# A change to a kernel

A Trainium2 kernel in raw Bass. Each change is traced through the code before it is run; then its result is given, and at the end why.

## The inputs

From the reference program:

~~~python
kernel_name = 'mk_gnn_preln_d2_gnn_r16_832a70'
~~~

The reference program's inputs, by name, type and shape:

~~~text
x: float32 [1250, 512]
src: int32 [21250]
dst: int32 [21250]
L0_gnn_W: float32 [512, 512]
L0_gnn_b_w: float32 [512]
L0_gnn_a: float32 [1024]
L0_gnn_b_a: float32 []
L1_gnn_gate_W: float32 [512, 4]
L1_gnn_gate_b: float32 [4]
L1_gnn_Wl: float32 [4, 2, 512, 512]
L1_gnn_bl: float32 [4, 2, 512]
L1_gnn_Wr: float32 [4, 2, 512, 512]
~~~

## The kernel

This version passes the check below. Parts that the changes do not touch are left out, as marked.

~~~python
from contextlib import ExitStack
import concourse.bass as bass
from concourse import mybir
F32 = mybir.dt.float32
F32R = mybir.dt.float32r
BF16 = mybir.dt.bfloat16
F16 = mybir.dt.float16
I32 = mybir.dt.int32
ALU = mybir.AluOpType
ACT = mybir.ActivationFunctionType
AX = mybir.AxisListType
class Signal:
    def __init__(self, sem, start=0):
        self.sem, self.start = sem, start
    def __call__(self, base, k=0, R=0):
        return self.sem, base + (self.start + k - R)
def gnn_kernel(nc, x, src, dst, W0, b_w, a_vec, b_a, gate_W, gate_b, Wl, bl, Wr, out):
    N, D = x.shape
    E = src.shape[0]
    NE = Wl.shape[0]
    P = 125
    T = N // P
    KC = D // 128
# ... lines 24 to 32 left out
    RA = 5
    Q = 2 * P
# ... lines 35 to 41 stand in the diff
    x_v = x.rearrange("(t p) d -> p t d", p=P)
    out_v = out.rearrange("(t p) d -> p t d", p=P)
    ctx = ExitStack()
    with ctx:
        base = ctx.enter_context(nc.sbuf_tensor("arena", [128, 212800], mybir.dt.uint8))
        origin = 16512
        def at(name, shape, dt, offset):
            return nc.alloc_sbuf_tensor_at(name, shape, dt, offset=origin + offset)
        R1, R2, R3, R4, R5 = 50016, 90976, 130976, 170976, 191456
        o5 = [R5]
        def keep(name, shape, dt):
            size = 1
            for n in shape[1:]:
                size *= n
            size *= 2 if dt in (F16, BF16) else 4
            t = at(name, shape, dt, o5[0])
            o5[0] += (size + 31) // 32 * 32
            return t
        rest = keep("rest", [P, T, 250], F32R)
# ... lines 61 to 67 stand in the diff
        x_stats = keep("x_stats", [P, T, 6], F32)
        x_mv = keep("x_mv", [P, T, 2], F32)
        std = keep("std", [P, T], F32)
        rstd = keep("rstd", [P, T], F32)
# ... lines 72 to 79 left out
        lg = keep("lg", [P, T, NE], F32)
        lg_s = keep("lg_s", [P, T, NE], F32)
        lg_e = keep("lg_e", [P, T, NE], F32)
        lg_m = keep("lg_m", [P, T], F32)
# ... lines 84 to 95 stand in the diff
        nat_lo = at("nat_lo", [P, T, D], F32R, R1 + 20480)
        xs = at("xs", [P, T, D], F32, R4)
        e_i = at("e_i", [HR, 4, P], I32, 0)
# ... lines 99 to 161 left out
        c_nat = at("c_nat", [P, 2, N], F32, R3 + 20000)
        slots = at("slots", [128, 2, 18432], F32R, 0)
        HE, W2 = slots[0:P, 0, 0:T * 1024], slots[:, 0, T * 1024:]
        HE, W2 = (HE.rearrange("p (t d) -> p t d", t=T), W2.rearrange("p (c d) -> p c d", c=2 * KC))
        W1_at = (73728, 187360)
        W1 = [at(f"W1_{k}", [128, KC, 1024], F32R, o) for k, o in enumerate(W1_at)]
        raw = at("raw", [128, KC, D], F32, R4)
        he_t = at("he_t", [P, 4, D], F32, R4 + 8192)
# ... lines 170 to 185 left out
        tile_f = route("tile_f", [P, NT + 1], F32)
# ... lines 187 to 196 left out
        n_e = route("n_e", [P, NE], F32)
        nt_e = route("nt_e", [P, NE], F32)
        end_e = route("end_e", [P, NE], F32)
        base_e = route("base_e", [P, NE], F32)
# ... lines 201 to 231 stand in the diff
            "he_out w2_out")
        t_out = signals("t_out0 t_out1 t_out2 t_out3")
# ... lines 234 to 247 stand in the diff
             "rows_ready rows_turned cols_ready spans_ready spans_spread n_ready n_summed tab_f_ready "
             "tab_turned tab_ready offset_p_ready onehot_p_ready")
        column_ready, step_ready, more_ready, batch_done, flag_ready = signals(
# ... lines 251 to 299 left out
        def f32(ap):
            return ap.bitcast(F32)
        def i32(ap):
            return ap.bitcast(I32)
        GROUPS = [range(0, 4), range(4, 7), range(7, T)]
        NGR = len(GROUPS)
# ... lines 306 to 311 stand in the diff
        def bank_of(x, g, t):
            return (x * NGR + g) % 2 * 4 + t - GROUPS[g][0]
        def cut_number(x, k):
# ... lines 315 to 321 stand in the diff
                             v.rearrange("(h r e) -> r h e", h=2, r=HR)).then_inc(edges_in.sem, 16)
            sp.dma_start(xs[:], x_v).then_inc(x_in.sem, 16)
            sp.dma_start(W0_f[:], W0.rearrange("(c k) d -> k c d", k=128)).then_inc(w0_in.sem, 16)
            sp.dma_start(bw_b[:], b_w.partition_broadcast(P)).then_inc(vec_in.sem, 16)
            sp.dma_start(a_b[:].rearrange("p a d -> p (a d)"), a_vec.partition_broadcast(P)).then_inc(vec_in.sem, 16)
            sp.dma_start(ba_c[:], b_a.partition_broadcast(P)).then_inc(vec_in.sem, 16)
            sp.dma_start(gb_b[:], gate_b.partition_broadcast(P)).then_inc(vec_in.sem, 16)
# ... lines 329 to 332 left out
            sp.dma_start(gw_f[:], gate_W.rearrange("(c k) e -> k c e", k=128)).then_inc(gw_in.sem, 16)
# ... lines 334 to 359 stand in the diff
            for x in range(NE):
# ... lines 361 to 405 stand in the diff
            step = [0]
            def link(ins):
                step[0] += 1
                ins.then_inc(pool_step.sem, 1)
                pool.wait_ge(*pool_step(step[0]))
            for s in (hw_lo_ready, pl_ready, summed, ag_lo_ready):
                pool.sem_inc(s.sem, s.start)
# ... lines 413 to 432 left out
            for k in range(SL):
                c = slice(HR + k * HR // SL, HR + (k + 1) * HR // SL)
                g.tensor_tensor(onehot_p[:, c, :], iota_p[:].unsqueeze(1).broadcast_to([P, HR // SL, P]),
                                e_pg[:, 0, c].unsqueeze(2).broadcast_to([P, HR // SL, P]),
                                ALU.subtract).then_inc(offset_p_ready.sem, 1)
            pool.wait_ge(*w0_hi_ready(1))
            g.tensor_tensor(W0_lo[:], W0_f[:], f32(W0_hi[:]), ALU.subtract).then_inc(w0_lo_ready.sem, 1)
            with pool.Fori(0, T) as t:
                pool.wait_ge(*hw_f_ready(t, 1))
                for k, prod in enumerate((prod_dst, prod_src)):
                    pool.wait_ge(*dots_ready(t * 2, k + 1, 2))
                    g.tensor_tensor(prod[:], hw_f[:], a_b[:, k, :], ALU.mult).then_inc(prod_ready.sem, 1)
                pool.wait_ge(*hw_hi_ready(t, 1))
                g.tensor_tensor(nat_lo[:, bass.ds(t, 1), :].rearrange("p o d -> p (o d)"), hw_f[:],
                                f32(nat_hi[:, bass.ds(t, 1), :].rearrange("p o d -> p (o d)")),
                                ALU.subtract).then_inc(hw_lo_ready.sem, 1)
            with pool.Fori(0, QN) as q:
                for s in range(T):
                    pool.wait_ge(*ph_ready(q * T, s + 1))
                    pool.wait_ge(*p_used(q * T, s + 1, RA))
                    g.tensor_tensor(p_lo[:, s % RA, :], p_f[:, s % RA, :], f32(p_hi[:, s % RA, :]),
                                    ALU.subtract).then_inc(pl_ready.sem, 1)
                    if s == 1:
                        pool.wait_ge(*den_done(q, 1, 1))
                        g.tensor_tensor(p_sum[:], p_f[:, 0, :], p_f[:, 1, :], ALU.add).then_inc(summed.sem, 1)
                    elif s > 1:
                        pool.wait_ge(*summed(q * (T - 1), s - 1))
                        g.tensor_tensor(p_sum[:], p_sum[:], p_f[:, s % RA, :], ALU.add).then_inc(summed.sem, 1)
            for t in range(T):
                pool.wait_ge(*h2_hi_ready(t + 1))
                g.tensor_tensor(nat_lo[:, t, :], h2_f[:, t % RA, :], f32(nat_hi[:, t, :]),
                                ALU.subtract).then_inc(h2_lo_ready.sem, 1)
            def cut_rest(q):
                apart(pool)
                pool.wait_ge(*ag_done(q * KC))
                pool.dma_start(rest_raw[:], ct_d[:, :, bass.ds(q * Q, Q)]).then_inc(rest_in.sem, 16)
                pool.wait_ge(*rest_in(q * 16, 16))
                g.tensor_tensor(rest[:], rest_raw[:], f32(CT_hi[:, :, bass.ds(q * Q, Q)]),
                                ALU.subtract).then_inc(rest_ready.sem, 1)
            beyond = counts_beyond(pool)
# ... lines 473 to 479 stand in the diff
                for c in range(KC):
                    pool.wait_ge(*ag_hi_ready(q * KC, c + 1))
                    g.tensor_tensor(agT_lo[:, c, bass.ds(q * Q, Q)], ag_f[:, c % 2, :],
                                    f32(agT_hi[:, c, bass.ds(q * Q, Q)]), ALU.subtract).then_inc(ag_lo_ready.sem, 1)
            pool.wait_ge(*ag_done(QN * KC))
# ... lines 485 to 488 left out
            g.tensor_copy(tile_f[:], tile_i[:]).then_inc(marks_ready.sem, 1)
# ... lines 490 to 492 left out
            for e in range(NE):
                last = g.memset(first_e[:, e:e + 1], float(e * N))
# ... lines 495 to 501 stand in the diff
            for k in range(2):
                for t in range(T):
                    g.indirect_dma_start(rec_d, bass.IndirectOffsetOnAxis(ap=place_i[k][:, t:t + 1], axis=0),
                                         fields[k][:, t, :], None).then_inc(fields_out.sem, 16)
            pool.wait_ge(*fields_out(16 * 2 * T))
            pool.dma_start(rec[:], rows).then_inc(rec_in.sem, 16)
# ... lines 508 to 511 left out
            def gather_counts(i):
                gather(crow[i % 2][:], c_d, i, 0, crow_in[i % 2])
            def gather_hidden(i):
# ... lines 515 to 529 stand in the diff
                if i + 2 < NT:
                    pool.wait_ge(*crow_turned(3 * (i + 1)))
                    gather_counts(i + 2)
# ... lines 533 to 543 stand in the diff
        def _(act):
            a = nc.scalar
            def copy(o, i):
                return a.activation(o, i, ACT.Copy)
            for s in (window_out, dots_ready, ze_ready, ph_ready):
                act.sem_inc(s.sem, s.start)
            act.wait_ge(*rows_turned(1))
            copy(e_pg[:].rearrange("p a c -> p (a c)"), ps[0:P, 7, 0:2 * NCH]).then_inc(cols_ready.sem, 1)
            act.wait_ge(*w0_in(16))
            copy(W0_hi[:], W0_f[:]).then_inc(w0_hi_ready.sem, 1)
# ... lines 554 to 556 left out
            def norm(t):
                a.activation(h_f[:], xs[:, bass.ds(t, 1), :].rearrange("p o d -> p (o d)"), ACT.Relu,
                             bias=shift[:, bass.ds(t, 1)], scale=rstd[:, bass.ds(t, 1)]).then_inc(h_ready.sem, 1)
            def product_parts(t):
                apart(act)
                act.wait_ge(*hw_f_ready(t, 1))
                copy(nat_hi[:, bass.ds(t, 1), :].rearrange("p o d -> p (o d)"), hw_f[:]).then_inc(hw_hi_ready.sem, 1)
# ... lines 564 to 568 left out
            def tile_and_batch(b, first, last):
                act.wait_ge(*turned(b, 1))
                act.wait_ge(*hw_done(b, 1, 1))
                copy(hT_hi[:], ps[:, 5, 0:KC * P].rearrange("p (c n) -> p c n", n=P)).then_inc(hT_hi_ready.sem, 1)
# ... lines 573 to 587 left out
            for k, n in enumerate(SPREAD):
                act.wait_ge(*sd_spread(k + 1))
                copy(row[0:P, 4 * k * P:(4 * k + n) * P], ps[0:P, SPREAD_BANKS[k], 0:n * P]).then_inc(row_ready.sem, 1)
            with act.Fori(0, QN) as q:
                for s in range(T + 2):
# ... lines 593 to 596 left out
                    if s >= 2:
# ... lines 598 to 601 left out
                        copy(p_hi[:, u % RA, :], p_f[:, u % RA, :]).then_inc(ph_ready.sem, 1)
                    if s >= T + 2 - 6:
                        r = s - (T + 2 - 6)
# ... lines 605 to 611 stand in the diff
            copy(gw_hi[:], gw_f[:]).then_inc(gw_hi_ready.sem, 1)
# ... lines 613 to 615 left out
            for s in range(T + 1):
                if s < T:
# ... lines 618 to 620 left out
                    a.activation(h2_f[:, s % RA, :], xs[:, s, :], ACT.Relu, bias=shift[:, s:s + 1],
                                 scale=rstd[:, s:s + 1]).then_inc(h2_ready.sem, 1)
                if s >= 1:
                    t = s - 1
                    act.wait_ge(*h2_ready(t + 1))
                    copy(nat_hi[:, t, :], h2_f[:, t % RA, :]).then_inc(h2_hi_ready.sem, 1)
                    act.wait_ge(*turned2(t + 1))
                    copy(h2T_hi[:, :, t * P:(t + 1) * P], ps[:, TURN[t % 4], 0:KC * P].rearrange(
# ... lines 629 to 639 stand in the diff
                if k == 0:
# ... lines 641 to 643 left out
                elif x > 0:
                    act.wait_ge(*w2_out(16 * x))
                for c in range(KC):
                    hi = W1[k][:, c, 0:D] if k < 2 else W2[:, (k - 2) * KC + c, 0:D]
                    copy(hi, raw[:, c, :]).then_inc(w_hi_ready.sem, 1)
            def hidden(x, g):
# ... lines 650 to 674 stand in the diff
                if i > 0:
                    act.wait_ge(*acc_ready(i))
# ... lines 677 to 686 stand in the diff
                    turned_high(i)
# ... lines 688 to 694 left out
        def _(dve):
            v = nc.vector
            step = [0]
            def link(ins):
                step[0] += 1
                ins.then_inc(dve_step.sem, 1)
                dve.wait_ge(*dve_step(step[0]))
            for s in (hT_lo_ready, hw_f_ready, pf_ready, x2_ready, inv_row_ready, ag_f_ready):
                dve.sem_inc(s.sem, s.start)
# ... lines 704 to 710 left out
            v.scalar_tensor_tensor(e_g[:], e_dst, float(T), e_t[:], ALU.mult, ALU.add).then_inc(rows_ready.sem, 1)
# ... lines 712 to 731 left out
            v.tensor_scalar(tab_f[:, 1:2], tab_f[:, 1:2], -1.0, None, ALU.add).then_inc(n_ready.sem, 1)
# ... lines 733 to 737 left out
            v.tensor_scalar(flag_i[:, 0:1], fl_f[:, 1:2], EXACT, None, ALU.is_gt).then_inc(flag_ready.sem, 1)
# ... lines 739 to 838 left out
            def weights(q, before):
                for s in range(T + 3):
# ... lines 841 to 843 left out
                    if 1 <= s <= T:
# ... lines 845 to 847 left out
                        v.scalar_tensor_tensor(z_l[:, u % RA, :], z_c[:, u % RA, :], SLOPE, z_c[:, u % RA, :],
                                               ALU.mult, ALU.max).then_inc(zl_ready.sem, 1)
# ... lines 850 to 867 left out
            v.tensor_tensor(gw_lo[:], gw_f[:], f32(gw_hi[:]), ALU.subtract).then_inc(gw_lo_ready.sem, 1)
# ... lines 869 to 871 left out
            for s in range(T + 1):
                if s < T:
                    v.tensor_copy(CT_hi[:, s, :], CT[:, s, :]).then_inc(ct_hi_ready.sem, 1)
                    dve.wait_ge(*h2T_hi_ready(s + 1))
                    v.tensor_tensor(h2T_lo[:, :, s * P:(s + 1) * P], ps[:, TURN[s % 4], 0:KC * P].rearrange(
                        "p (c n) -> p c n", n=P), f32(h2T_hi[:, :, s * P:(s + 1) * P]),
                                    ALU.subtract).then_inc(h2T_lo_ready.sem, 1)
# ... lines 879 to 887 left out
            v.tensor_tensor(lg_s[:], lg[:], over_experts(lg_m[:]), ALU.subtract).then_inc(lg_s_ready.sem, 1)
            with dve.Fori(0, QN) as q:
# ... lines 890 to 894 left out
                v.reciprocal(row[:, bass.ds(q * Q, Q)], row[:, bass.ds(q * Q, Q)]).then_inc(inv_row_ready.sem, 1)
# ... lines 896 to 901 left out
            def cut_low(x, k):
                for c in range(KC):
                    w = W1[k][:, c, :] if k < 2 else W2[:, (k - 2) * KC + c, :]
                    dve.wait_ge(*w_hi_ready(KC * cut_number(x, k) + c + 1))
# ... lines 906 to 912 stand in the diff
                                            accum_out=inv_deg[:, t:t + 1]))
            dve.sem_inc(inv_deg_ready.sem, 1)
            dve.wait_ge(*lg_e_ready(1))
            link(v.tensor_reduce(lg_m[:], lg_e[:], AX.X, ALU.add))
# ... lines 917 to 929 left out
            def hidden(x, g):
                def pre(t):
# ... lines 932 to 938 stand in the diff
                def low(t):
                    n = x * T + t
                    dve.wait_ge(*he_hi_ready(n + 1))
                    v.scalar_tensor_tensor(HE[:, t, D:], he_t[:, n % 4, :], 0.0, f32(HE[:, t, 0:D]), ALU.max,
                                           ALU.subtract).then_inc(he_lo_ready.sem, 1)
# ... lines 944 to 952 left out
            def places():
# ... lines 954 to 958 left out
                link(v.memset(base_e[:, 0:1], 0.0))
                for t in range(1, T):
                    link(v.tensor_tensor(place[:, t, :], place[:, t - 1, :], total[:, t - 1, :], ALU.add))
# ... lines 962 to 972 stand in the diff
                dve.wait_ge(*marks_ready(5))
                link(v.tensor_scalar(tile_e[:], tile_f[0:1, 0:NT], end_e[0:1, 0:1], None, ALU.is_ge))
                for e in range(1, NE - 1):
# ... lines 976 to 986 stand in the diff
                    link(v.tensor_tensor(nth[:, :, e], nth[:, :, e - 1], mask[:, :, e], ALU.add))
                for k in range(2):
                    link(v.scalar_tensor_tensor(picked[:], nth[:], float(k + 1), mask[:], ALU.is_equal, ALU.mult))
                    v.tensor_tensor(prod[0][:], picked[:], place[:], ALU.mult)
# ... lines 991 to 1006 left out
            def counts_in(i):
                if i > 0:
# ... lines 1009 to 1023 stand in the diff
                    cut_low(x, 1)
# ... lines 1025 to 1034 left out
                    cut_low(x + 1, 0)
                hidden(x, 2)
# ... lines 1037 to 1054 stand in the diff
                dve.wait_ge(*tg_ready(i + 1))
# ... lines 1056 to 1062 stand in the diff
                if i == 0:
                    counts_in(1)
# ... lines 1065 to 1073 left out
        def _(pe):
            mm = nc.tensor.matmul
            for s in (step_used, more_used, hw_done, p_used, den_done, ag_done, tiles_done):
                pe.sem_inc(s.sem, s.start)
# ... lines 1078 to 1222 left out
            pe.wait_ge(*ag_f_ready(QN * KC))
            pe.wait_ge(*ag_hi_ready(QN * KC))
            pe.wait_ge(*ag_lo_ready(QN * KC))
            def half(x, g, t, k):
# ... lines 1227 to 1233 left out
                for c in range(KC):
                    if g == 0 and t == 0:
                        pe.wait_ge(*w_lo_ready(KC * cut_number(x, k) + c + 1))
# ... lines 1237 to 1239 left out
            def turn_rows(i):
# ... lines 1241 to 1243 left out
                    with pe.If(beyond):
                        pe.wait_ge(*ctl_ready(3 * i))
# ... lines 1246 to 1253 stand in the diff
                    for t in tiles:
                        last = half(x, g, t, 0)
# ... lines 1256 to 1267 left out
            pe.wait_ge(*table_ready(1))
            def slot_of(i):
# ... lines 1270 to 1277 stand in the diff
            def turn_hidden(i):
                pe.wait_ge(*hrow_in[i % 4](16 * (i // 4 + 1)))
# ... lines 1280 to 1290 stand in the diff
                    pe.wait_ge(*pre_ready((NE - 1) * T + GROUPS[-1][0] + 1))
                    pe.wait_ge(*he_lo_ready((NE - 1) * T + 1))
                else:
                    pe.wait_ge(*agn_ready(i))
# ... lines 1295 to 1311 left out
            def turn_means(i):
                pe.wait_ge(*agn_ready(i + 1))
                if i > 0:
                    pe.wait_ge(*aggT_lo_ready(i))
# ... lines 1316 to 1326 stand in the diff
                elif i == 0:
                    pe.wait_ge(*pre_ready((NE - 1) * T + GROUPS[-1][2] + 1))
                for j, (here, (hi, lo)) in enumerate(((heT_lo_ready, heT), (aggT_lo_ready, aggT))):
# ... lines 1330 to 1334 left out
                last.then_inc(tiles_done.sem, 1)
            for i in range(NT):
                k, he_here, w2_here = slot_of(i)
# ... lines 1338 to 1365 left out
~~~

## The check

Each version is built for the chip and then run in the instruction-level simulator with its race detector on. The run must end, and the outputs must be finite and agree with the reference within bounds. A version can fail by a data race, a semaphore race, a deadlock, NaN or inf, wrong values, a read of memory that it has not written, or a refusal by the build. The simulator fills memory that was never written with NaN and refuses most reads of bytes that still belong to an earlier tile.

## Change 1, to the kernel above

~~~diff
--- before.py
+++ after.py
@@ -35,7 +35,8 @@
     SLOPE, EPS = 0.2, 1e-5
     EXP_MAX = 88.7
     EXACT = 4096.0
-    NT = (2 * N - NE) // P + NE
+    S = 128
+    NT = (2 * N - NE) // S + NE
     LE = (1, 2, 3, 0)
     assert N == T * P and D == KC * 128 and E == NCH * P and NCH == 2 * HR == NG * G
     assert N == NW * W and NW == T * BW and WT <= 512 and NE == 4
@@ -61,7 +62,7 @@
         rest_raw = at("rest_raw", [P, T, 250], F32, R5)
         prod_src = at("prod_src", [P, D], F32, o5[0])
         ag_f = keep("ag_f", [128, 2, Q], F32)
-        o5[0] = row_at = R5 + 12320
+        o5[0] = row_at = R5 + 12288
         row = keep("row", [128, N], F32)
         ident = keep("ident", [128, 128], F32)
         ones = keep("ones", [P, 128], F32)
@@ -84,12 +85,11 @@
         lg_r = keep("lg_r", [P, T], F32)
         rank = keep("rank", [P, T, NE], F32)
         cmp = keep("cmp", [P, T], F32)
-        tab_t = keep("tab_t", [1, NT, 4], I32)
-        tab_l = keep("tab_l", [1, 2], I32)
+        tab_t = keep("tab_t", [1, NT + 1, 5], I32)
         rec_at = o5[0]
         ones_r = keep("ones_r", [P, 128], F32R)
-        rec = at("rec", [P, NT, 8], F32, rec_at)
-        assert rec_at + NT * 32 <= 212800
+        rec = at("rec", [S, NT, 8], F32, rec_at)
+        assert rec_at + NT * 32 <= 212832
         CT = at("CT", [P, T, N], F32, 0)
         CT_hi = at("CT_hi", [P, T, N], F32R, 0)
         nat_hi = at("nat_hi", [P, T, D], F32R, R1)
@@ -201,31 +201,32 @@
         tile_e = route("tile_e", [1, NT], F32)
         tile_h = route("tile_h", [1, NT], F32)
         assert o6[0] <= 40960
-        crow = [at(f"crow_{k}", [P, N], F32, 147456 + 5024 * k) for k in range(2)]
-        CTs = at("CTs", [P, T, P], F32R, 157504)
-        hrow = [at(f"hrow_{k}", [P, D], F32, 162528 + 2048 * k) for k in range(4)]
-        assert 162528 + 4 * 2048 <= R4
-        b2_b = at("b2_b", [P, NE, D], F32, R4)
-        acc = [at(f"acc_{k}", [P, D], F32, 179168 + 2048 * k) for k in range(2)]
-        agn = at("agn", [P, D], F32, 200384)
-        tm = at("tm", [P, D], F32, 185312)
-        CTl = at("CTl", [P, T, P], F32R, 187360)
-        tg = at("tg", [P, D], F32, 183264)
-        heT_b, aggT_b = (at(n, [128, 2, KC, P], F32R, 192384 + 4000 * k) for k, n in enumerate(("heT", "aggT")))
+        crow = [at(f"crow_{k}", [S, N], F32, 147456 + 5024 * k) for k in range(2)]
+        CTs = at("CTs", [P, T, S], F32R, 157504)
+        hrow = [at(f"hrow_{k}", [S, D], F32, 162624 + 2048 * k) for k in range(4)]
+        assert 162624 + 4 * 2048 <= R4
+        b2_b = at("b2_b", [S, NE, D], F32, R4)
+        acc = [at(f"acc_{k}", [S, D], F32, 179168 + 2048 * k) for k in range(2)]
+        tg = at("tg", [S, D], F32, 183264)
+        tm = at("tm", [S, D], F32, 185312)
+        CTl = at("CTl", [P, T, S], F32R, 187360)
+        heT_b, aggT_b = (at(n, [128, 2, KC, S], F32R, 192480 + 4096 * k) for k, n in enumerate(("heT", "aggT")))
+        agn = at("agn", [S, D], F32, 200672)
+        assert 200672 + 2048 <= row_at
         heT, aggT = ([b[:, k] for k in range(2)] for b in (heT_b, aggT_b))
         ct_d = nc.dram_tensor("ct_d", [P, T, N], F32).ap()
         c_d = nc.dram_tensor("c_d", [N, N], F32).ap()
-        he_d = nc.dram_tensor("he_d", [NE, P, T, 1024], F32).ap()
-        w2_d = nc.dram_tensor("w2_d", [NE, 128, 2 * KC, 1024], F32).ap()
+        he_d = nc.dram_tensor("he_d", [NE, T, P, 1024], F32).ap()
+        w2_d = nc.dram_tensor("w2_d", [NE, 2 * KC, 128, 1024], F32).ap()
         t_d = nc.dram_tensor("t_d", [NE, P, T, D], F32).ap()
-        rec_d = nc.dram_tensor("rec_d", [NT * P, 8], F32).ap()
+        rec_d = nc.dram_tensor("rec_d", [NT * S, 8], F32).ap()
         ps = ctx.enter_context(nc.psum_tensor("ps", [128, 8, 512], F32))
         def signals(names, start=0):
             return [Signal(ctx.enter_context(nc.semaphore(n)), start) for n in names.split()]
         edges_in, x_in, w0_in, vec_in, gw_in, ct_out, x2_out, rest_in = signals(
             "edges_in x_in w0_in vec_in gw_in ct_out x2_out rest_in")
         c_turned, c_nat_ready = signals("c_turned c_nat_ready")
-        (c_out,) = signals("c_out", 32)
+        (c_out,) = signals("c_out", 64)
         (raw_in, b1_in, w_hi_ready, w_lo_ready, inv_deg_ready, wl_done, l1_done, pre_ready, he_hi_ready, he_lo_ready,
          he_out, w2_out) = signals(
             "raw_in b1_in w_hi_ready w_lo_ready inv_deg_ready wl_done l1_done pre_ready he_hi_ready he_lo_ready "
@@ -234,14 +235,14 @@
         (marks_ready, route_ready, mask_ready, route_done, fields_ready, default_out, fields_out, rec_in,
          table_ready) = signals(
             "marks_ready route_ready mask_ready route_done fields_ready default_out fields_out rec_in table_ready")
-        b2_in, he_in, w2_in, tiles_done = signals("b2_in he_in w2_in tiles_done", 1)
+        b2_in, he_in, w2_in, tiles_done, out_stored = signals("b2_in he_in w2_in tiles_done out_stored", 1)
         crow_in = signals("crow_in0 crow_in1")
         hrow_in = signals("hrow_in0 hrow_in1 hrow_in2 hrow_in3")
         acc_in = signals("acc_in0 acc_in1")
         (crow_turned, cts_ready, ctl_ready, hrow_used, heT_hi_ready, heT_lo_ready, agg_done, agn_ready, agg_turned,
-         aggT_hi_ready, aggT_lo_ready, tm_ready, tg_ready, acc_ready, out_stored) = signals(
+         aggT_hi_ready, aggT_lo_ready, tm_ready, tg_ready, acc_ready, settled) = signals(
             "crow_turned cts_ready ctl_ready hrow_used heT_hi_ready heT_lo_ready agg_done agn_ready agg_turned "
-            "aggT_hi_ready aggT_lo_ready tm_ready tg_ready acc_ready out_stored")
+            "aggT_hi_ready aggT_lo_ready tm_ready tg_ready acc_ready settled")
         consts, pool_step, dve_step = signals("consts pool_step dve_step")
         (rows_ready, rows_turned, cols_ready, spans_ready, spans_spread, n_ready, n_summed, tab_f_ready,
          tab_turned, tab_ready, offset_p_ready, onehot_p_ready) = signals(
@@ -306,6 +307,7 @@
         QN = N // Q
         CONSTS = 10
         TURNS = (4, 4, 2)
+        CUTS = (slice(0, 112), slice(112, P))
         TURN = (0, 1, 5, 6)
         SPREAD, SPREAD_BANKS = (4, 4, 2), (7, 5, 6)
         SL = 5
@@ -315,7 +317,7 @@
             return 4 * x + k
         @block.sync
         def _(sp):
-            for s in (c_out, b2_in, he_in, w2_in):
+            for s in (c_out, b2_in, he_in, w2_in, out_stored):
                 sp.sem_inc(s.sem, s.start)
             for k, v in enumerate((src, dst)):
                 sp.dma_start(e_i[:, 2 * k:2 * k + 2, :],
@@ -334,26 +336,25 @@
             with sp.Fori(0, QN) as q:
                 for i in range(2):
                     sp.wait_ge(*c_nat_ready(q * 6, 3 * i + 3))
-                    sp.dma_start(c_d[bass.ds(q * Q + i * P, P), :], c_nat[:, i, :]).then_inc(c_out.sem, 16)
+                    for m in CUTS:
+                        sp.dma_start(c_d[bass.ds(q * Q + i * P + m.start, m.stop - m.start), :], c_nat[m, i, :]
+                                     ).then_inc(c_out.sem, 16)
             sp.wait_ge(*x2_ready(T))
-            sp.dma_start(out_v, xs[:]).then_inc(x2_out.sem, 16)
-            def load_raw(x, k):
-                w = (Wl, Wr)[k % 2][LE[x], k // 2].rearrange("(c k) d -> k c d", k=128)
-                sp.dma_start(raw[:], w).then_inc(raw_in.sem, 16)
+            for m in CUTS:
+                sp.dma_start(out_v[m], xs[m]).then_inc(x2_out.sem, 16)
             def load_b1(x):
                 sp.dma_start(b1_b[:, x % 2, :], bl[LE[x], 0, :].partition_broadcast(P)).then_inc(b1_in.sem, 16)
             def store_group(x, g):
                 for t in GROUPS[g]:
                     sp.wait_ge(*pre_ready(x * T, t + 1))
-                    sp.dma_start(t_d[LE[x], :, t, :], he_t[:, (x * T + t) % 4, :]).then_inc(t_out[(x * T + t) % 4].sem, 16)
+                    n = (x * T + t) % 4
+                    for m in CUTS:
+                        sp.dma_start(t_d[LE[x], m, t, :], he_t[m, n, :]).then_inc(t_out[n].sem, 16)
                     if x < NE - 1:
                         sp.wait_ge(*he_lo_ready(x * T, t + 1))
-                        sp.dma_start(he_d[LE[x], :, t, :], f32(HE[:, t, :])).then_inc(he_out.sem, 16)
-            sp.wait_ge(*x2_out(16))
-            sp.wait_ge(*h2_ready(T))
-            load_raw(0, 0)
-            sp.wait_ge(*w_lo_ready(KC))
-            load_raw(0, 1)
+                        for m in CUTS:
+                            sp.dma_start(he_d[LE[x], t, m, :], f32(HE[m, t, :])).then_inc(he_out.sem, 16)
+            sp.wait_ge(*x2_out(32))
             sp.wait_ge(*inv_deg_ready(1))
             load_b1(0)
             load_b1(1)
@@ -361,45 +362,43 @@
                 if 0 < x < NE - 1:
                     sp.wait_ge(*b1_in(16 * (x + 1)))
                     load_b1(x + 1)
-                sp.wait_ge(*w_lo_ready(KC * (cut_number(x, 1) + 1)))
-                load_raw(x, 2)
                 store_group(x, 0)
-                sp.wait_ge(*w_lo_ready(KC * (cut_number(x, 2) + 1)))
-                load_raw(x, 3)
                 store_group(x, 1)
                 sp.wait_ge(*w_lo_ready(KC * (cut_number(x, 3) + 1)))
                 if x < NE - 1:
-                    load_raw(x + 1, 0)
-                    sp.dma_start(w2_d[LE[x]], f32(W2)).then_inc(w2_out.sem, 16)
-                    sp.wait_ge(*w_lo_ready(KC * (cut_number(x + 1, 0) + 1)))
-                    load_raw(x + 1, 1)
+                    sp.dma_start(w2_d[LE[x]].rearrange("c k d -> k c d"), f32(W2)).then_inc(w2_out.sem, 16)
                 else:
-                    sp.dma_start(b2_b[:],
-                                 bl[:, 1, :].partition_broadcast(P)).then_inc(b2_in.sem, 16)
+                    sp.dma_start(b2_b[:], bl[:, 1, :].partition_broadcast(S)).then_inc(b2_in.sem, 16)
                 store_group(x, 2)
             sp.wait_ge(*l1_done(NE * T))
-            sp.wait_ge(*he_out(16 * (NE - 1) * T))
+            sp.wait_ge(*he_out(32 * (NE - 1) * T))
             sp.wait_ge(*w2_out(16 * (NE - 1)))
             sp.wait_ge(*table_ready(1))
+            HE_IN, W2_IN = 32 * T, 16 * 2 * KC
             def load_expert(e):
                 k = e % 2
-                for n, m in ((0, 112), (112, P)):
-                    sp.dma_start(f32(slots[n:m, k, 0:T * 1024]), he_d[e, n:m].rearrange("p t d -> p (t d)")
-                                 ).then_inc(he_in.sem, 16)
-                sp.dma_start(f32(slots[:, k, T * 1024:]), w2_d[e].rearrange("p c d -> p (c d)")
-                             ).then_inc(w2_in.sem, 16)
+                for t in range(T):
+                    if t >= 2:
+                        sp.wait_ge(*he_in(HE_IN * (e - 1), 32 * (t - 1)))
+                    for m in CUTS:
+                        sp.dma_start(f32(slots[m, k, t * 1024:(t + 1) * 1024]), he_d[e, t, m]).then_inc(he_in.sem, 16)
+                for c in range(2 * KC):
+                    if c >= 2:
+                        sp.wait_ge(*w2_in(W2_IN * (e - 1), 16 * (c - 1)))
+                    sp.dma_start(f32(slots[:, k, (T + c) * 1024:(T + c + 1) * 1024]), w2_d[e, c]
+                                 ).then_inc(w2_in.sem, 16)
             load_expert(1)
             for e in (2, 3):
-                sp.wait_ge(*he_in(32 * (e - 1)))
-                sp.wait_ge(*w2_in(16 * (e - 1)))
+                sp.wait_ge(*he_in(HE_IN * (e - 1)))
+                sp.wait_ge(*w2_in(W2_IN * (e - 1)))
                 if e == 2:
                     sp.wait_ge(*he_lo_ready(NE * T))
-                done = sp.value_load(tab_l[0:1, e - 2:e - 1], min_val=1, max_val=NT + 1)
+                done = sp.value_load(tab_t[0:1, NT:NT + 1, e - 2:e - 1], min_val=1, max_val=NT + 1)
                 sp.wait_ge(tiles_done.sem, done)
                 load_expert(e)
             sp.wait_ge(*out_stored(16 * NT))
-            sp.wait_ge(*he_in(32 * (NE - 1)))
-            sp.wait_ge(*w2_in(16 * (NE - 1)))
+            sp.wait_ge(*he_in(HE_IN * (NE - 1)))
+            sp.wait_ge(*w2_in(W2_IN * (NE - 1)))
         @block.gpsimd
         def _(pool):
             g = nc.gpsimd
@@ -473,7 +472,7 @@
             with pool.If(beyond):
                 pool.wait_ge(*ct_out(16))
                 pool.wait_ge(*ct_hi_ready(T))
-            pool.wait_ge(*c_out(32 * QN))
+            pool.wait_ge(*c_out(64 * QN))
             with pool.Fori(0, QN) as q:
                 with pool.If(beyond):
                     cut_rest(q)
@@ -495,7 +494,7 @@
             last.then_inc(marks_ready.sem, 1)
             link(g.memset(rec[:], 0.0))
             link(g.iota(i32(rec[:, :, 2]), pattern=[[0, NT]], base=N, channel_multiplier=0))
-            rows = rec_d.rearrange("(i p) w -> p i w", p=P)
+            rows = rec_d.rearrange("(i p) w -> p i w", p=S)
             pool.dma_start(rows, rec[:]).then_inc(default_out.sem, 16)
             pool.wait_ge(*default_out(16))
             pool.wait_ge(*fields_ready(1))
@@ -515,15 +514,16 @@
                 gather(hrow[i % 4][:], t_d.rearrange("e p t d -> (e p t) d"), i, 1, hrow_in[i % 4])
             def gather_sum(i):
                 gather(acc[i % 2][:], out, i, 0, acc_in[i % 2])
-            pool.wait_ge(*c_out(32 * QN))
+            pool.wait_ge(*c_out(64 * QN))
             pool.wait_ge(*wl_done(NE * NGR))
             for i in range(2):
                 gather_counts(i)
             for s in t_out:
-                pool.wait_ge(*s(16 * NE * T // 4))
+                pool.wait_ge(*s(32 * NE * T // 4))
             for i in range(4):
                 gather_hidden(i)
-            pool.wait_ge(*x2_out(16))
+            pool.wait_ge(*x2_out(32))
+            pool.wait_ge(*table_ready(1))
             pool.wait_ge(*he_lo_ready(NE * T))
             gather_sum(0)
             for i in range(NT):
@@ -533,11 +533,17 @@
                 if i + 3 < NT and i >= 1:
                     pool.wait_ge(*hrow_used(i))
                     gather_hidden(i + 3)
+                if i + 1 < NT:
+                    earlier = pool.value_load(tab_t[0:1, i + 1:i + 2, 3:4], min_val=1, max_val=16 * NT + 1)
+                if i > 0:
+                    pool.wait_ge(*out_stored(16 * i))
                 pool.wait_ge(*acc_ready(i + 1))
                 g.indirect_dma_start(out, bass.IndirectOffsetOnAxis(ap=i32(rec[:, i, 2:3]), axis=0), acc[i % 2][:], None,
                                      bounds_check=N - 1, oob_is_err=False).then_inc(out_stored.sem, 16)
                 if i + 1 < NT:
-                    pool.wait_ge(*out_stored(16 * (i + 1)))
+                    pool.wait_ge(out_stored.sem, earlier)
+                    pool.sem_inc(settled.sem, 1)
+                    pool.wait_ge(*settled(i + 1))
                     gather_sum(i + 1)
             pool.wait_ge(*out_stored(16 * NT))
         @block.scalar
@@ -605,7 +611,7 @@
                         n = TURNS[r % 3]
                         act.wait_ge(*c_turned(q * 6, r + 1))
                         if r == 0:
-                            act.wait_ge(*c_out(q * 32, 32, 32))
+                            act.wait_ge(*c_out(q * 64, 64, 64))
                         copy(c_nat[:, r // 3, r % 3 * 4 * P:(r % 3 * 4 + n) * P], ps[0:P, 6 + r % 2, 0:n * P]
                              ).then_inc(c_nat_ready.sem, 1)
             act.wait_ge(*gw_in(16))
@@ -629,11 +635,18 @@
                         "p (c n) -> p c n", n=P)).then_inc(h2T_hi_ready.sem, 1)
             act.wait_ge(*lg_s_ready(1))
             a.activation(lg_e[:], lg_s[:], ACT.Exp).then_inc(lg_e_ready.sem, 1)
+            act.wait_ge(*x2_out(32))
+            act.wait_ge(*h2_ready(T))
+            act.dma_start(raw[:], Wl[LE[0], 0].rearrange("(c k) d -> k c d", k=128)).then_inc(raw_in.sem, 16)
             with act.Fori(0, QN) as q:
                 for c in range(KC):
                     apart(act)
                     act.wait_ge(*ag_f_ready(q * KC, c + 1))
                     copy(agT_hi[:, c, bass.ds(q * Q, Q)], ag_f[:, c % 2, :]).then_inc(ag_hi_ready.sem, 1)
+            def load_raw(x, k):
+                w = (Wl, Wr)[k % 2][LE[x], k // 2].rearrange("(c k) d -> k c d", k=128)
+                act.wait_ge(*w_lo_ready(KC * cut_number(x, k)))
+                act.dma_start(raw[:], w).then_inc(raw_in.sem, 16)
             def cut_high(x, k):
                 n = cut_number(x, k)
                 act.wait_ge(*raw_in(16 * (n + 1)))
@@ -650,25 +663,30 @@
                 for t in GROUPS[g]:
                     act.wait_ge(*pre_ready(x * T, t + 1))
                     if x > 0:
-                        act.wait_ge(*he_out(16 * x * T))
+                        act.wait_ge(*he_out(32 * x * T))
                     a.activation(HE[:, t, 0:D], he_t[:, (x * T + t) % 4, :], ACT.Relu).then_inc(he_hi_ready.sem, 1)
             act.wait_ge(*ag_done(QN * KC))
             cut_high(0, 0)
+            load_raw(0, 1)
             act.wait_ge(*ag_lo_ready(QN * KC, 0, 0))
             for x in range(NE):
                 cut_high(x, 1)
+                load_raw(x, 2)
                 hidden(x, 0)
                 cut_high(x, 2)
+                load_raw(x, 3)
                 hidden(x, 1)
                 cut_high(x, 3)
                 if x < NE - 1:
+                    load_raw(x + 1, 0)
                     cut_high(x + 1, 0)
+                    load_raw(x + 1, 1)
                 hidden(x, 2)
             act.wait_ge(*rec_in(16))
             act.wait_ge(*l1_done(NE * T))
             def turned_high(i):
                 act.wait_ge(*hrow_used(i + 1))
-                a.activation(heT[0], ps[:, 3, 0:KC * P].rearrange("p (c n) -> p c n", n=P), ACT.Relu
+                a.activation(heT[0], ps[:, 3, :].rearrange("p (c n) -> p c n", n=S), ACT.Relu
                              ).then_inc(heT_hi_ready.sem, 1)
             def gated(i):
                 act.wait_ge(*tm_ready(i + 1))
@@ -677,10 +695,10 @@
                 a.activation(tg[:], tm[:], ACT.Relu, scale=rec[:, i, 3:4]).then_inc(tg_ready.sem, 1)
             def mean(i):
                 act.wait_ge(*agg_done(i + 1))
-                a.activation(agn[:], ps[0:P, 4, :], ACT.Copy, scale=rec[:, i, 4:5]).then_inc(agn_ready.sem, 1)
+                a.activation(agn[:], ps[:, 4, :], ACT.Copy, scale=rec[:, i, 4:5]).then_inc(agn_ready.sem, 1)
             def mean_high(i):
                 act.wait_ge(*agg_turned(i + 1))
-                copy(aggT[0], ps[:, 5, 0:KC * P].rearrange("p (c n) -> p c n", n=P)
+                copy(aggT[0], ps[:, 5, :].rearrange("p (c n) -> p c n", n=S)
                      ).then_inc(aggT_hi_ready.sem, 1)
             for i in range(NT):
                 if i > 0:
@@ -906,7 +924,7 @@
                     v.tensor_tensor(w[:, D:], raw[:, c, :], f32(w[:, 0:D]), ALU.subtract).then_inc(w_lo_ready.sem, 1)
             cut_low(0, 0)
             cut_low(0, 1)
-            dve.wait_ge(*x2_out(16))
+            dve.wait_ge(*x2_out(32))
             for t in range(T):
                 link(v.tensor_tensor_reduce(out=diag_out[:], in0=row[0:P, t * P:(t + 1) * P], in1=ident[0:P, 0:P],
                                             scale=1.0, scalar=0.0, op0=ALU.mult, op1=ALU.add,
@@ -932,7 +950,7 @@
                     n = x * T + t
                     dve.wait_ge(*l1_done(n + 1))
                     if n >= 4:
-                        dve.wait_ge(*t_out[n % 4](16 * (n // 4)))
+                        dve.wait_ge(*t_out[n % 4](32 * (n // 4)))
                         dve.wait_ge(*he_lo_ready(n - 3))
                     v.tensor_tensor(he_t[:, n % 4, :], ps[0:P, bank_of(x, g, t), :], b1_b[:, x % 2, :], ALU.add
                                     ).then_inc(pre_ready.sem, 1)
@@ -962,11 +980,11 @@
                 link(v.tensor_tensor(n_e[:], place[:, T - 1, :], total[:, T - 1, :], ALU.add))
                 link(v.tensor_scalar(nt_e[:], n_e[:], 0.0, None, ALU.is_gt))
                 for k in range(1, T):
-                    link(v.scalar_tensor_tensor(nt_e[:], n_e[:], float(k * P), nt_e[:], ALU.is_gt, ALU.add))
+                    link(v.scalar_tensor_tensor(nt_e[:], n_e[:], float(k * S), nt_e[:], ALU.is_gt, ALU.add))
                 link(v.tensor_copy(end_e[:, 0:1], nt_e[:, 0:1]))
                 for e in range(1, NE):
                     link(v.tensor_tensor(end_e[:, e:e + 1], end_e[:, e - 1:e], nt_e[:, e:e + 1], ALU.add))
-                link(v.tensor_scalar(base_e[:, 1:NE], end_e[:, 0:NE - 1], float(P), None, ALU.mult))
+                link(v.tensor_scalar(base_e[:, 1:NE], end_e[:, 0:NE - 1], float(S), None, ALU.mult))
                 link(v.tensor_tensor(place[:], place[:], before, ALU.add))
                 link(v.tensor_tensor(place[:], place[:], base_e[:].unsqueeze(1).broadcast_to([P, T, NE]), ALU.add))
             def tables():
@@ -976,11 +994,18 @@
                     link(v.scalar_tensor_tensor(tile_e[:], tile_f[0:1, 0:NT], end_e[0:1, e:e + 1], tile_e[:],
                                                 ALU.is_ge, ALU.add))
                 link(v.tensor_scalar(tile_h[:], tile_e[:], 2.0, -2.0, ALU.is_ge, ALU.mult))
-                v.tensor_tensor(tab_t[:, :, 0], tile_e[:], tile_h[:], ALU.add)
-                v.tensor_scalar(tab_t[:, :, 1], tile_e[:], 32.0, 1.0, ALU.mult, ALU.add)
-                v.tensor_scalar(tab_t[:, :, 2], tile_e[:], 16.0, 1.0, ALU.mult, ALU.add)
-                v.tensor_copy(tab_t[:, :, 3], tile_e[:])
-                v.tensor_scalar(tab_l[:], end_e[0:1, 0:2], 1.0, None, ALU.add).then_inc(table_ready.sem, 1)
+                v.tensor_tensor(tab_t[:, 0:NT, 0], tile_e[:], tile_h[:], ALU.add)
+                v.tensor_scalar(tab_t[:, 0:NT, 1], tile_e[:], 32.0 * T, 1.0, ALU.mult, ALU.add)
+                v.tensor_scalar(tab_t[:, 0:NT, 2], tile_e[:], 32.0 * KC, 1.0, ALU.mult, ALU.add)
+                link(v.tensor_copy(tab_t[:, 0:NT, 4], tile_e[:]))
+                link(v.tensor_scalar(tile_h[:], tile_f[0:1, 0:NT], end_e[0:1, 0:1], end_e[0:1, 0:1], ALU.is_ge,
+                                     ALU.mult))
+                for e in range(1, NE - 1):
+                    link(v.tensor_scalar(tile_e[:], tile_f[0:1, 0:NT], end_e[0:1, e:e + 1], nt_e[0:1, e:e + 1],
+                                         ALU.is_ge, ALU.mult))
+                    link(v.tensor_tensor(tile_h[:], tile_h[:], tile_e[:], ALU.add))
+                v.tensor_scalar(tab_t[:, 0:NT, 3], tile_h[:], 16.0, 1.0, ALU.mult, ALU.add)
+                v.tensor_scalar(tab_t[:, NT, 0:2], end_e[0:1, 0:2], 1.0, None, ALU.add).then_inc(table_ready.sem, 1)
             def records():
                 link(v.tensor_copy(nth[:, :, 0], mask[:, :, 0]))
                 for e in range(1, NE):
@@ -1009,15 +1034,15 @@
                     dve.wait_ge(*agg_done(i))
                 for r, n in enumerate(TURNS):
                     dve.wait_ge(*crow_turned(3 * i + r + 1))
-                    v.tensor_copy(CTs[:, 4 * r:4 * r + n, :], ps[0:P, r, 0:n * P].rearrange("p (c n) -> p c n", n=P)
+                    v.tensor_copy(CTs[:, 4 * r:4 * r + n, :], ps[0:P, r, 0:n * S].rearrange("p (c n) -> p c n", n=S)
                                   ).then_inc(cts_ready.sem, 1)
                 with dve.If(beyond):
                     dve.wait_ge(*cts_ready(3 * (i + 1)))
                     if i == 0:
                         dve.wait_ge(*l1_done(NE * T))
                     for r, n in enumerate(TURNS):
-                        v.tensor_tensor(CTl[:, 4 * r:4 * r + n, :], ps[0:P, r, 0:n * P].rearrange(
-                            "p (c n) -> p c n", n=P), f32(CTs[:, 4 * r:4 * r + n, :]), ALU.subtract
+                        v.tensor_tensor(CTl[:, 4 * r:4 * r + n, :], ps[0:P, r, 0:n * S].rearrange(
+                            "p (c n) -> p c n", n=S), f32(CTs[:, 4 * r:4 * r + n, :]), ALU.subtract
                                         ).then_inc(ctl_ready.sem, 1)
             for x in range(NE):
                 if x > 0:
@@ -1037,18 +1062,18 @@
             dve.wait_ge(*rec_in(16))
             def turned_low(i):
                 dve.wait_ge(*heT_hi_ready(i + 1))
-                v.scalar_tensor_tensor(heT[1], ps[:, 3, 0:KC * P].rearrange("p (c n) -> p c n", n=P), 0.0,
+                v.scalar_tensor_tensor(heT[1], ps[:, 3, :].rearrange("p (c n) -> p c n", n=S), 0.0,
                                        f32(heT[0]), ALU.max, ALU.subtract).then_inc(heT_lo_ready.sem, 1)
             def mean_low(i):
                 dve.wait_ge(*aggT_hi_ready(i + 1))
-                v.tensor_tensor(aggT[1], ps[:, 5, 0:KC * P].rearrange("p (c n) -> p c n", n=P), f32(aggT[0]),
+                v.tensor_tensor(aggT[1], ps[:, 5, :].rearrange("p (c n) -> p c n", n=S), f32(aggT[0]),
                                 ALU.subtract).then_inc(aggT_lo_ready.sem, 1)
             def biased(i):
-                e = dve.value_load(tab_t[0:1, i:i + 1, 3:4], min_val=0, max_val=NE - 1)
+                e = dve.value_load(tab_t[0:1, i:i + 1, 4:5], min_val=0, max_val=NE - 1)
                 dve.wait_ge(*tiles_done(i + 1))
                 if i > 0:
                     dve.wait_ge(*tg_ready(i))
-                v.tensor_tensor(tm[:], ps[0:P, 6 + i % 2, :], b2_b[:, bass.ds(e, 1), :].rearrange("p o d -> p (o d)"),
+                v.tensor_tensor(tm[:], ps[:, 6 + i % 2, :], b2_b[:, bass.ds(e, 1), :].rearrange("p o d -> p (o d)"),
                                 ALU.add).then_inc(tm_ready.sem, 1)
             def summed_up(i):
                 dve.wait_ge(*acc_in[i % 2](16 * (i // 2 + 1)))
@@ -1056,7 +1081,7 @@
                 v.tensor_tensor(acc[i % 2][:], acc[i % 2][:], tg[:], ALU.add).then_inc(acc_ready.sem, 1)
             dve.wait_ge(*b2_in(16))
             for s in t_out:
-                dve.wait_ge(*s(16 * NE * T // 4))
+                dve.wait_ge(*s(32 * NE * T // 4))
             for i in range(NT):
                 if i > 0:
                     biased(i - 1)
@@ -1246,8 +1271,8 @@
                 for r, n in enumerate(TURNS):
                     for k in range(n):
                         t = 4 * r + k
-                        last = nc.tensor.transpose(ps[0:P, r, k * P:(k + 1) * P], crow[i % 2][:, t * P:(t + 1) * P],
-                                                   ident[0:P, 0:P])
+                        last = nc.tensor.transpose(ps[0:P, r, k * S:(k + 1) * S], crow[i % 2][:, t * P:(t + 1) * P],
+                                                   ident[:])
                     last.then_inc(crow_turned.sem, 1)
             for x in range(NE):
                 for g, tiles in enumerate(GROUPS):
@@ -1270,8 +1295,8 @@
                 _, (k,) = nc.values_load_multi_w_load_instructions(
                     tab_t[0:1, i:i + 1, 0:1], engines=[pe.engine], min_val=0, max_val=1,
                     skip_runtime_bounds_check_because="it is 0 or 1")
-                he_here = pe.value_load(tab_t[0:1, i:i + 1, 1:2], min_val=1, max_val=32 * (NE - 1) + 1)
-                w2_here = pe.value_load(tab_t[0:1, i:i + 1, 2:3], min_val=1, max_val=16 * (NE - 1) + 1)
+                he_here = pe.value_load(tab_t[0:1, i:i + 1, 1:2], min_val=1, max_val=32 * T * (NE - 1) + 1)
+                w2_here = pe.value_load(tab_t[0:1, i:i + 1, 2:3], min_val=1, max_val=32 * KC * (NE - 1) + 1)
                 return within(k, 0, 1, skip_runtime_bounds_check_because="it is 0 or 1"), he_here, w2_here
             def part(k, row, first, n):
                 return slots[0:n, bass.ds(k, 1), first:first + D].rearrange("p o d -> p (o d)")
@@ -1280,11 +1305,11 @@
                 if i > 0:
                     pe.wait_ge(*heT_lo_ready(i))
                 for c in range(KC):
-                    last = nc.tensor.transpose(ps[:, 3, c * P:(c + 1) * P], hrow[i % 4][:, c * 128:(c + 1) * 128],
-                                               ident[0:P, 0:P])
+                    last = nc.tensor.transpose(ps[:, 3, c * S:(c + 1) * S], hrow[i % 4][:, c * 128:(c + 1) * 128],
+                                               ident[:])
                 last.then_inc(hrow_used.sem, 1)
             def neighbours(i, k, he_here):
-                o = ps[0:P, 4, :]
+                o = ps[:, 4, :]
                 pe.wait_ge(he_in.sem, he_here)
                 pe.wait_ge(*cts_ready(3 * i + 1))
                 if i == 0:
@@ -1316,11 +1341,11 @@
                 else:
                     pe.wait_ge(*pre_ready((NE - 1) * T + GROUPS[-1][1] + 1))
                 for c in range(KC):
-                    last = nc.tensor.transpose(ps[:, 5, c * P:(c + 1) * P], agn[:, c * 128:(c + 1) * 128],
-                                               ident[0:P, 0:P])
+                    last = nc.tensor.transpose(ps[:, 5, c * S:(c + 1) * S], agn[:, c * 128:(c + 1) * 128],
+                                               ident[:])
                 last.then_inc(agg_turned.sem, 1)
             def transformed(i, k, w2_here):
-                o = ps[0:P, 6 + i % 2, :]
+                o = ps[:, 6 + i % 2, :]
                 pe.wait_ge(w2_in.sem, w2_here)
                 if i > 1:
                     pe.wait_ge(*tm_ready(i - 1))
~~~

### Trace

1. The diff in order.
- `NT` is computed with `S = 128`. `row_at` drops 32 bytes, `tab_t` becomes `[1, NT+1, 5]` and absorbs `tab_l`, and `rec` gets 128 partitions.
- The tile-phase buffers `crow`, `CTs`, `hrow`, `acc`, `tg`, `tm`, `CTl`, `heT`, `aggT`, `agn` are resized. `he_d` and `w2_d` are laid out by chunk.
- `c_out` starts at 64 and `out_stored` at 1; `settled` is new; `CUTS` splits stores in two.
- SP: split stores, raw loads gone, `load_expert` in chunks with waits between them.
- Pool: `earlier` and `settled` replace the full store wait. ACT: issues the raw loads.
- DVE: route constants, new table columns. PE: 128-wide transposes and outputs.

2. Sizes. T=10, P=125, so N=1250; D=512, KC=4. `NT` = 2496//128+4 = 23, as before. The sum of ceil(n_e/128) with sum 2500 is at most 23, and k up to 9 in `nt_e` covers n_e ≤ 1280. Routing fits.

3. Space. `rest` 10016 + `ag_f` 2016 = 12032, and `prod_src` ends at R5+12064, so row at R5+12288 = 203744 is clear. W1[1] ends at 187360+16384 = 203744, touching exactly.
- `crow_1` ends 157480; `CTs` 157504–162624; `hrow` ends 170816 ≤ 170976.
- `b2_b` ends 179168, `acc` 183264, `tg` 185312, `tm` 187360, `CTl` 192480, `heT`/`aggT` 200672, `agn` 202720 ≤ 203744.
- `tab_t` is 480 bytes against 384+32 and `row_at` drops 32, so `rec_at` moves +32. The new bound ends at 16512+212832 = 229344, below 224 KiB = 229376. It leaves the arena by up to 32 bytes, and no other printed tensor lies there.

4. PE shapes. `crow[:, t*P:(t+1)*P]` is [128,125], and its transpose is [125,128] into `ps[0:P, r, k*S:...]`. Four are 512 fp32, one full 2 KiB bank. `heT` and `aggT` are 4×128 = 512 columns. The identity is now 128×128, matching 128 input partitions. `o = ps[:, 4, :]` matches the 128-column `CTs`. Legal.

5. Padding records. `g.memset(rec[:], 0.0)` and the iota cover 128 partitions, so padding gathers row 0 and scatters at index N, which is skipped under `bounds_check=N - 1`. No unwritten read.

6. Split stores. `c_out` per q is 2×2×16 = 64; ACT waits 64+64q, exactly all earlier q. `t_out[n%4]` gets 32 per tile and DVE waits 32·(n//4), with only one pair outstanding per slot. `he_out` is 32 per tile, total 32·30. `x2_out` is waited at 32 everywhere printed. All are full counts.

7. Raw loads on ACT. Could `raw` land on live `xs`? ACT waits `x2_out(32)` and `h2_ready(T)` first, closing it. Later `load_raw(x, k)` waits `w_lo_ready(KC * cut_number(x, k))`, so DVE has read the previous raw, and each low cut waited on the high cut. Deadlock? `load_raw(0,1)` waits 4, given by `cut_low(0, 0)`. `load_raw(x+1,1)` waits `cut_low(x + 1, 0)`, which DVE runs before `hidden(x, 2)`. The position of `cut_low(x, 2)` is left out; the printed order suggests a mirror of ACT's.

8. Table columns. For tile j, column 3 sums (j≥end0)·end0, (j≥end1)·nt1 and (j≥end2)·nt2, the expert's first tile. With ends 5, 10, 15: j=7 gives 5, j=16 gives 15. The value is 16·first+1. Links stand before each reuse of `tile_h` and `tile_e`. `he_here` = 320e+1 matches 2·10·16 per expert, and `w2_here` = 128e+1 matches 8·16. Pool waits `table_ready(1)` before loading. Clean.

9. Out gathers. Can `gather_sum(i + 1)` meet scatter i? Within one expert the real rows are distinct; a new expert makes `earlier` = 16(i+1)+1, the full count. Scatter i waits `out_stored(16 * i)`, so `acc[(i+1)%2]` is free and scatters are serial. A padding read of row 0 meets a write only if node 0 lies in the tile just before the padded tile of the same expert. As node 0 takes a low place, that needs an expert of about one or two tiles. The passing `rec_d` scatters are mutually unordered already, so whole-tensor conflicts are not what is judged.

10. `load_expert(1)`. SP issues chunk t as two DMAs, each `.then_inc(he_in.sem, 16)`. At t=0 and t=1 there is no wait, so four DMAs are in flight on one semaphore. At t=2 it runs `sp.wait_ge(*he_in(HE_IN * (e - 1), 32 * (t - 1)))`, value 0+1+32 = 33. Which increments bring 1 to 33? Up to 64 may arrive: both of chunk 0, both of chunk 1, or a mixture. Does the queue order them? The Trainium skill's DMA page says completion is not FIFO per issuing engine, and that two DMAs in flight sharing one semaphore let a wait pass on the later one's engine increments; it asks for one semaphore per in-flight slot.

11. Middle and last trips. At t=5 the wait is 129: chunks 0–4 are issued, offering up to 161, and the previous wait proved only 97. Chunks 3 and 4 can both fill it. At t=9 the wait is 257 against 289 issued. `w2_in` repeats this: at c=2 the wait is 17 with two DMAs out, 33 possible. This holds for experts 1, 2 and 3.

12. Does anything read on those partial counts? Consumers wait 321 or `he_in(HE_IN * (e-1))`, full totals, so the data is sound. The waits themselves remain ambiguous. Every other multi-DMA wait printed either takes the full total or uses rotating semaphores (`t_out`, `hrow_in`, `acc_in`, `crow_in`), so these are the only waits of their kind in view.

13. Weighing. Values, space and data ordering trace clean. The waits of step 10 occur on every run and can be met by different DMA increments, which the check names as a semaphore race. That is ranked first, ahead of the rare row-0 overlap and the unseen `cut_low(x, 2)` order. The doubt is whether DMAs of one SP queue count as ordered. The forecast is a semaphore race in `load_expert(1)` at t=2.

Verdict before the run: it fails with a semaphore race (chance of passing: 36 in 100).

### Result

The version failed with a semaphore race.

~~~text
SemaphoreRace: SP (I-504) waits for semaphore $137 he_in >= 33, which can be met by SP (I-499) (incremented it to 17), SP (I-500) (incremented it to 33) and also by SP (I-501) (incremented it to 49), SP (I-502) (incremented it to 65): on hardware the wait may pass after either.
~~~

## Trying a fix

Step 10 found this fault: `he_in >= 33` is its t=2 wait, while chunk 0 (I-499, I-500) and chunk 1 (I-501, I-502) are outstanding. Each wait needs the full issued count; step 11's `w2_in` waits need the same repair.

~~~diff
--- before.py
+++ after.py
@@ -379,11 +379,11 @@
                 k = e % 2
                 for t in range(T):
-                    if t >= 2:
-                        sp.wait_ge(*he_in(HE_IN * (e - 1), 32 * (t - 1)))
+                    if t > 0 and t % 2 == 0:
+                        sp.wait_ge(*he_in(HE_IN * (e - 1), 32 * t))
                     for m in CUTS:
                         sp.dma_start(f32(slots[m, k, t * 1024:(t + 1) * 1024]), he_d[e, t, m]).then_inc(he_in.sem, 16)
                 for c in range(2 * KC):
-                    if c >= 2:
-                        sp.wait_ge(*w2_in(W2_IN * (e - 1), 16 * (c - 1)))
+                    if c > 0 and c % 2 == 0:
+                        sp.wait_ge(*w2_in(W2_IN * (e - 1), 16 * c))
                     sp.dma_start(f32(slots[:, k, (T + c) * 1024:(T + c + 1) * 1024]), w2_d[e, c]
                                  ).then_inc(w2_in.sem, 16)
~~~

At t=2 the wait becomes 65, exactly the start plus four DMAs; at c=2 it becomes 33. Every later wait likewise takes all increments issued, at most two chunks stay outstanding on each semaphore, and totals 321 and 129 for the first expert are unchanged. No wait exceeds what is issued, so no deadlock follows. The remaining risk is a hidden fault in the tile phase, chiefly the overlap of `gather_sum(i + 1)` with scatter i. Chance of passing: 77 in 100.

The patched version stopped with an error in the simulator.

~~~text
RuntimeError: Attempt to update semaphore #140 out_stored in software dma but it must start at 0 and instead its value is 1
~~~

### A second try, on top of the first

The first try's fault no longer shows, and another from the same change does. Semaphore #140 `out_stored` was declared with start 1, and SP's opening loop raises it to 1. Its DMA increments come from Pool's scatters, which are software DMAs and require the semaphore to start at 0; `c_out`, `b2_in`, `he_in` and `w2_in` are raised by SP's own DMAs. The start made the runtime wait, 16·first+1, at least 1. A repair must start the semaphore at 0 and drop the table's +1, or a new expert would wait for 16(i+1)+1 with only 16(i+1) available. Multiplying `max(first, 1)` by 16 also avoids a wait for 0. After scatter 0 it waits for 16, that scatter's full count; later 16 is already proved by `out_stored(16 * i)`.

~~~diff
--- before.py
+++ after.py
@@ -236,5 +236,6 @@
          table_ready) = signals(
             "marks_ready route_ready mask_ready route_done fields_ready default_out fields_out rec_in table_ready")
-        b2_in, he_in, w2_in, tiles_done, out_stored = signals("b2_in he_in w2_in tiles_done out_stored", 1)
+        b2_in, he_in, w2_in, tiles_done = signals("b2_in he_in w2_in tiles_done", 1)
+        (out_stored,) = signals("out_stored")
         crow_in = signals("crow_in0 crow_in1")
         hrow_in = signals("hrow_in0 hrow_in1 hrow_in2 hrow_in3")
@@ -318,5 +319,5 @@
         @block.sync
         def _(sp):
-            for s in (c_out, b2_in, he_in, w2_in, out_stored):
+            for s in (c_out, b2_in, he_in, w2_in):
                 sp.sem_inc(s.sem, s.start)
             for k, v in enumerate((src, dst)):
@@ -535,5 +536,5 @@
                     gather_hidden(i + 3)
                 if i + 1 < NT:
-                    earlier = pool.value_load(tab_t[0:1, i + 1:i + 2, 3:4], min_val=1, max_val=16 * NT + 1)
+                    earlier = pool.value_load(tab_t[0:1, i + 1:i + 2, 3:4], min_val=16, max_val=16 * NT)
                 if i > 0:
                     pool.wait_ge(*out_stored(16 * i))
@@ -1005,5 +1006,5 @@
                                          ALU.is_ge, ALU.mult))
                     link(v.tensor_tensor(tile_h[:], tile_h[:], tile_e[:], ALU.add))
-                v.tensor_scalar(tab_t[:, 0:NT, 3], tile_h[:], 16.0, 1.0, ALU.mult, ALU.add)
+                v.tensor_scalar(tab_t[:, 0:NT, 3], tile_h[:], 1.0, 16.0, ALU.max, ALU.mult)
                 v.tensor_scalar(tab_t[:, NT, 0:2], end_e[0:1, 0:2], 1.0, None, ALU.add).then_inc(table_ready.sem, 1)
             def records():
~~~

`out_stored` is now 0 at the first scatter, and every wait on it through `Signal` follows the new start. The table gives 16 to 16·22, within the declared bounds and never above 16(i+1), so the runtime wait can be met. Scatters stay serial, so full counts leave no ambiguity. The remaining risk is that the detector objects to `gather_sum(i + 1)` reading `out` beside scatter i, a path the stopped run likely never reached. Chance of passing: 70 in 100.

The patched version passed the check.

The run confirms both repairs together; the patched version was not run on a chip. It ends the ambiguous counts and starts `out_stored` at 0. The chunk waits add more order than the data need: at every second chunk all earlier ones must have landed, so the next chunk no longer overlaps the one just issued. `gather_sum(1)` now always waits for scatter 0, an overlap given up even within one expert.

## Why change 1 failed

An increment that a wait did not count is safe if ordered after the wait or after the counted increments; the second chunk's were ordered after neither. Before the change `load_expert` had no partial wait: only full totals were taken.

The second fault has its own rule, in the message and on the Trainium skill's DMA page: a semaphore must be 0 at its first DMA use, which the message applies to software DMA. Before the change `out_stored` had no start value.

On a chip the chunk wait could pass early, but it guards no data. It would only let further loads be issued sooner, so for that wait the printed code points to an objection of the checker alone (not run).

The trace in hindsight. The forecast was right. Step 10 decided it; step 12 correctly found that no reader depends on the partial counts. The message settles the closing doubt: for a wait on the semaphore they share, the increments of DMAs in flight on one SP queue do not count as ordered.

The trace missed the second fault. Step 1 notes `out_stored` at 1, and step 9 counts with that start in 16(i+1)+1, but neither asks whether Pool's scatters may raise a semaphore that does not start at 0.

Step 12 overreaches with "either takes the full total or uses rotating semaphores": `pool.wait_ge(out_stored.sem, earlier)` can be a partial-count wait, though `pool.wait_ge(*out_stored(16 * i))` leaves one scatter in flight, so any value below the full count has been reached already.

Step 7 rested on left-out lines for `cut_low(x, 2)`; the passing run shows no deadlock there. Step 9's row-0 overlap stays possible in the patched version for other inputs: the run passed on the drawn ones, and for i > 0 `gather_sum(i + 1)` may still start beside scatter i.

To carry over. When a load is split into several DMAs on one semaphore with pacing waits between them, compare each wait's value with everything already issued: if later DMAs that are ordered neither after the wait nor after the counted DMAs can supply the count, the wait is a semaphore race even where no reader relies on it. When a semaphore gets a start value, check also which engine's DMAs raise it: one raised by software DMA has to start at 0.
